# PixArt-style block: cross-attention, quantised feed-forward, windowed attention, routed expert feed-forward

A Trainium2 kernel in raw Bass, and a series of changes to it. Each change is traced through the code, then its result is given.

The kernel keeps one hand-written instruction stream per engine, and each stream loops `for i in range(-1, B + 3)`, calling stage functions at batch offsets such as `i + 1`, `i - 1` and `i - 3`, so several batches are in flight. Keys and queries are split into three bf16 terms, stacked over 96 partitions of `kst` and `qst` through DRAM, and extended by rows for the delta terms, the ones and the negated maxima. PE writes scores to PSUM, DVE takes maxima, ACT takes exponentials, and later stages run the quantised feed-forward and the windowed attention. Temporary buffers such as `nat_f`, `qw_a`, `eb3` and `kst` lie inside `W`, which the expert weights later fill. Only semaphore counts and each engine's program order arrange the work.

## The kernel

This version passes the check below. Parts that the changes do not touch are left out, as marked.

~~~python
import concourse.bass as bass
from concourse import mybir
from contextlib import ExitStack, nullcontext
def pixart_block(nc, A, out):
    fp32 = mybir.dt.float32
    bf16 = mybir.dt.bfloat16
    i32 = mybir.dt.int32
    ALU = mybir.AluOpType
    ACT = mybir.ActivationFunctionType
    X = mybir.AxisListType.X
    B, T, D = A["x"].shape
    L = A["ctx_1024"].shape[1]
    NH, DK = 16, 16
    KT = 3
    LT = L // KT
    DC = D // 128
    HM = NH // DC
    HG = 4
    NG = NH // HG
    F0 = A["w1T"].shape[1] // DC
    M0 = F0 // 128
    NE, _, F1 = A["L1_ffn_W1"].shape
    M1 = F1 // 128
    FB = F1 + D
    NT = B * T
    NB = NT // 128 + NE - 1
    SURE = -(-NT // 128)
    TERMS = [(0, 0), (0, 1), (0, 2), (1, 0), (1, 1), (2, 0)]
    KS = 16 * len(TERMS)
    KD = KS + 3
    KX = KD + 3
    MAGIC = 12582912.0
    EPS = 1e-5
    QMAX = 127.0
    ctx = ExitStack()
    with ctx:
        def sb(name, shape, dt=fp32):
            return ctx.enter_context(nc.sbuf_tensor(name, shape, dt))
        def sem(name):
            return ctx.enter_context(nc.semaphore(name))
        def dram(name, shape, dt=fp32):
            return nc.dram_tensor(name, shape, dt).ap()
# ... lines 43 to 50 left out
        XW = 2 * D + 2
        d_xs = dram("d_xs", [NB * 128, XW])
        EW = DC * F1 + M1 * D
        W = sb("W", [128, NE, EW])
        late = W[:, :, :].rearrange("p e n -> p (e n)")
        LATE0 = 3 * EW
        taken = [LATE0]
        def carve(words):
            a = taken[0]
            taken[0] += words
            assert taken[0] <= (NE - 1) * EW
            return late[:, a:a + words]
        kst = [carve(NH * L // 2).bitcast(bf16).rearrange("p (h l) -> p h l", h=NH) for _ in range(2)]
        qst = [carve(NH * T // 2).bitcast(bf16).rearrange("p (h t) -> p h t", h=NH) for _ in range(2)]
        pexp = [carve(KT * HG * T).rearrange("p (k n) -> p k n", k=KT) for _ in range(2)]
        vaug = [carve(KT * NH * 32).rearrange("p (k h c) -> p k h c", k=KT, h=NH) for _ in range(2)]
        kf = carve(DC * L).rearrange("p (m l) -> p m l", m=DC)
        kr = carve(DC * L).rearrange("p (m l) -> p m l", m=DC)
        kt3 = carve(3 * DC * L // 2).bitcast(bf16).rearrange("p (m t l) -> p m t l", t=3, m=DC)
        nat_f = [W[:, 2, i * 2048:(i + 1) * 2048] for i in range(2)]
        qw_a = [W[:, 1, i * 2048:(i + 1) * 2048] for i in range(2)]
        eb3 = W[0:NE, 0, 2048:2048 + 3 * FB // 2].bitcast(bf16).rearrange("e (t f) -> e t f", t=3)
        WqT = sb("WqT", [128, DC, DC, 128])
        WkT = sb("WkT", [128, DC, DC, 128])
        WvT = sb("WvT", [128, DC, D])
# ... lines 76 to 80 left out
        C_ID, C_BQ, C_BK, C_BV, C_CW, C_CB, C_WR, C_TAU, C_BO, C_BR, C_END = CONST_COLS
# ... lines 82 to 96 left out
        expo = sb("expo", [128, 1])
        wsum = sb("wsum", [128, 2])
        wscl = sb("wscl", [128, 2, 2])
        spare = kst[1][0:B].rearrange("p h l -> p (h l)")
        prep8 = spare[:, 0:12 * L].bitcast(fp32).rearrange("p (k l) -> p k l", k=6)
        prepb = spare[:, 12 * L:15 * L].rearrange("p (k l) -> p k l", k=3)
        prepi = sb("prepi", [B, 1], i32)
        prepc = sb("prepc", [B, 5])
        HOLD = 12752
        hold = sb("hold", [128, HOLD])
        used = [0]
        def hb(rows, *dims, dt=fp32):
            n = 1
            for d in dims:
                n *= d
            words = n if dt == fp32 else (n + 1) // 2
            a = used[0]
            used[0] += words
            assert used[0] <= HOLD, used[0]
            v = hold[0:rows, a:a + words]
            if dt != fp32:
                v = v.bitcast(dt)
            if len(dims) == 2:
                v = v.rearrange("p (a b) -> p a b", a=dims[0])
            if len(dims) == 3:
                v = v.rearrange("p (a b c) -> p a b c", a=dims[0], b=dims[1])
            return v
# ... lines 124 to 135 left out
        xq = hb(T, D, dt=bf16)
        xqT = hb(128, DC, T, dt=bf16)
        amc = hb(128, T)
        cxT = [None] * 4
        for n in range(4):
            cxT[(B + n) % 4] = hb(128, DC, L)
        FREE = used[0] - DC * L
        cx_t = hb(LT, KT, D)
        x2 = hb(T, D)
        zero = hb(128, D + 1)
        x3 = zero[0:T, 0:D]
        xm = hb(T, D)
        ebn = hold[0:NE, used[0]:used[0] + FB]
        msk = hb(T, 3, L)
        al = hb(T, L)
        alT = hb(LT, KT, T)
# ... lines 152 to 203 left out
        ps = ctx.enter_context(nc.psum_tensor("ps", [128, 8, 512], fp32))
# ... lines 205 to 230 left out
        c_sb = sem("c_sb")
        cnt_ps = sem("cnt_ps")
        const_loaded = sem("const_loaded")
        cxT_loaded = [sem(f"cxT_loaded{i}") for i in range(4)]
        wk_loaded = sem("wk_loaded")
        wqv_loaded = sem("wqv_loaded")
        wlate_loaded = sem("wlate_loaded")
# ... lines 238 to 263 left out
        km_made = sem("km_made")
        kr_made = sem("kr_made")
        kst_loaded = sem("kst_loaded")
        kt3_ready = sem("kt3_ready")
        lg_ready = sem("lg_ready")
        m_d = sem("m_d")
        m_e = sem("m_e")
# ... lines 271 to 358 left out
        def _(sp):
            def rows(b):
                if b >= 2:
                    sp.wait_ge(x0b_ready, b - 1)
                if b >= 1:
                    sp.wait_ge(xn0_ready, b)
                sp.dma_start(x0[b % 2][:, :], A["x"][b]).then_inc(x_loaded, 16)
            @batch
            def p_ctx(b):
                if b >= 4:
                    sp.wait_ge(v_ps, b - 3)
                    sp.wait_ge(sc_ps, b - 3)
                sp.dma_start(cxT[b % 4][:, :, :], A["ctxT"][b]).then_inc(cxT_loaded[b % 4], 16)
            @batch
            def p_rows(b):
                if b > 0:
                    rows(b)
            @batch
            def p_stackk(b):
                sp.wait_ge(kt3_ready, b + 1)
                sp.dma_start(d_k[b % 2].rearrange("m t p l -> p (m t) l"), kt3.rearrange("p m t l -> p (m t) l")).then_inc(k_written, 16)
                sp.wait_ge(k_written, 16 * (b + 1))
                if b == 1:
                    sp.wait_ge(mask_written, 16)
                if b >= 2:
                    sp.wait_ge(st_ps, 12 * (b - 1))
                src = d_k[b % 2].rearrange("m t (d h) l -> (t d) m (h l)", h=HM)
                for lo, n in ((0, 3), (48, 2), (80, 1)):
                    sp.dma_start(kst[b % 2][lo:lo + 16 * n].rearrange("p (m h) l -> p m (h l)", m=DC), src[0:16 * n]).then_inc(kst_loaded, 16)
                sp.dma_start(kst[b % 2][KS:KD], d_delta[b].unsqueeze(1).to_broadcast([3, NH, L])).then_inc(kst_loaded, 16)
            @batch
            def p_stackq(b):
# ... lines 391 to 398 left out
            def a_stack(b):
                sp.wait_ge(nmT_sb, b + 1)
                sp.dma_start(d_nm[b % 2], nmT[:, :]).then_inc(nm_written, 16)
                sp.wait_ge(nm_written, 16 * (b + 1))
                sp.dma_start(qst[b % 2][KD:KX].rearrange("p h t -> p (h t)"), d_nm[b % 2].rearrange("(t h) n -> t (h n)", t=3)).then_inc(nm_loaded, 16)
            @batch
            def u_cx(b):
                if b >= 1:
                    sp.wait_ge(c_ps, b)
                sp.dma_start(cx_t[:, :, :], A["ctx_1024"][b].rearrange("(k p) d -> p k d", p=LT)).then_inc(cxt_loaded, 16)
            @batch
            def u_mask(b):
                if b == 0:
                    sp.wait_ge(mask_written, 16)
                    sp.wait_ge(eb_made, 1)
                if b >= 1:
                    sp.wait_ge(al_ready, b)
                sp.dma_start(msk[:, :, :], d_mask[b].partition_broadcast(T).rearrange("t (k l) -> t k l", k=3)).then_inc(msk_loaded, 16)
# ... lines 417 to 425 left out
            @batch
            def w_mask(b):
                if b == 0:
                    sp.wait_ge(gauss_made, 1)
                    sp.dma_start(d_mask, prep8[:, 3:6, :].rearrange("b k l -> b (k l)")).then_inc(mask_written, 16)
            @batch
            def w_eb(b):
                if b == 0:
                    sp.wait_ge(eb_made, 1)
                    sp.dma_start(d_eb.rearrange("t e f -> e t f"), eb3).then_inc(eb_written, 16)
                    sp.wait_ge(eb_written, 16)
                    sp.wait_ge(filled, 4)
                    n = NB * XW // (D + 1)
                    sp.dma_start(d_xs.rearrange("(p j) w -> p (j w)", p=128).rearrange("p (n w) -> p n w", n=n),
                                 zero.unsqueeze(1).to_broadcast([128, n, D + 1])).then_inc(zeroed, 16)
            rows(0)
            p_ctx(0)
            sp.dma_start(WkT[:, :, :, :], A["WkT"]).then_inc(wk_loaded, 16)
            sp.dma_start(prep8[:, 0, :], A["fside_BxS2_0"]).then_inc(prep_loaded, 16)
            sp.dma_start(prepc[:, 0:1], A["condB_pt"].unsqueeze(1)).then_inc(win_loaded, 16)
            sp.dma_start(prepi[:, :], A["_lenS2"].unsqueeze(1)).then_inc(win_loaded, 16)
            for i, n in enumerate(("w1T", "w2T")):
                sp.dma_start(nat_f[i], A[n]).then_inc(f_loaded, 16)
            sp.wait_ge(delta_made, 1)
            sp.dma_start(d_delta, prepb[:, :, :]).then_inc(delta_written, 16)
            sp.wait_ge(delta_written, 16)
            sp.wait_ge(filled, 2)
            for i in range(-1, B + 3):
                if i < 2:
                    p_ctx(i + 2)
                if i >= 3:
                    p_ctx(i + 1)
                w_eb(i)
                p_rows(i + 2)
                u_mask(i - 1)
                a_stack(i)
                p_stackk(i + 1)
                u_store(i - 2)
                w_mask(i + 1)
                p_stackq(i + 1)
                u_cx(i - 1)
            sp.wait_ge(x2_ready, B)
            sp.wait_ge(eb_written, 16)
            sp.dma_start(ebt, d_eb.rearrange("t e f -> (t e) f")).then_inc(ebt_loaded, 16)
            sp.wait_ge(x3_stored, 16 * (B - 1))
# ... lines 471 to 487 left out
        def _(pe):
            def mm(o, l, r, start, stop):
                return pe.matmul(o, lhsT=l, rhs=r, start=start, stop=stop, skip_group_check=True)
            def tr(o, i, ident):
                n = i.shape[0]
                return pe.transpose(o, i, ident[0:n, 0:n])
            @batch
            def w_sum(b):
                if b == 0:
                    pe.wait_ge(ones_made, 1)
                    pe.wait_ge(wsum_made, 2)
                    mm(pU[:, 0:2], onesf[:, :], wsum[:, :], True, True).then_inc(prep_ps, 1)
            @batch
            def w_bo(b):
                if b == 0:
                    pe.wait_ge(wlate_loaded, 16 * 3)
                    for k in range(DC):
                        last = mm(pU[0:T, 0:D], bv[:, k:k + 1].to_broadcast([128, T]), WoT[:, k, :], k == 0, k == DC - 1)
                    last.then_inc(prep_ps, 1)
            @batch
            def p_cxT(b):
                if b == 0:
                    pe.wait_ge(const_loaded, 16)
                if b >= 1:
                    pe.wait_ge(q_evac, b)
# ... lines 513 to 519 left out
            def p_k(b):
                if b == 0:
                    pe.wait_ge(wk_loaded, 16)
                pe.wait_ge(cxT_loaded[b % 4], 16 * (b // 4 + 1))
                pe.wait_ge(xn0T_sb, b + 1)
                for m in range(DC):
                    for k in range(DC):
                        last = mm(pAB[:, m, 0:L], WkT[:, k, m, :], cxT[b % 4][:, k, :], k == 0, k == DC - 1)
                last.then_inc(k_ps, 1)
            @batch
            def p_vq(b):
                if b == 0:
                    pe.wait_ge(wqv_loaded, 32)
                pe.wait_ge(k_evac, b + 1)
                for t in range(KT):
                    for k in range(DC):
                        last = mm(pAB[0:LT, t // 2, (t % 2) * D:(t % 2) * D + D], cxT[b % 4][:, k, LT * t:LT * t + LT],
                                  WvT[:, k, :], k == 0, k == DC - 1)
                last.then_inc(v_ps, 1)
                for m in range(DC):
                    for k in range(DC):
                        last = mm(pAB[:, 1, D + T * m:D + T * m + T], WqT[:, k, m, :], xn0T[:, k, :], k == 0, k == DC - 1)
                last.then_inc(q_ps, 1)
            @batch
            def a_scores(b, h):
                if h == 0:
                    pe.wait_ge(kst_loaded, 64 * (b + 1))
                    pe.wait_ge(qst_loaded, 96 * (b + 1))
                if b >= 1 and h < 3:
                    pe.wait_ge(exp_done, KT * NG * b - 2 + h)
                if h >= 3:
                    pe.wait_ge(mx_done, NH * b + h - 2)
                mm(pS[h % 3][0:T, 0:L], qst[b % 2][0:KD, h, :], kst[b % 2][0:KD, h, :], True, True).then_inc(s_ps, 1)
            @batch
            def a_max(b):
                pe.wait_ge(nm_ready, b + 1)
                if b >= 1:
                    pe.wait_ge(o_evac, b)
                tr(pOb[0:3 * NH, 0:T], nm[:, :, :].rearrange("p t h -> p (t h)"), idb).then_inc(nmT_ps, 1)
            @batch
            def a_scoresT(b, g):
# ... lines 561 to 590 left out
            def t_onT(b):
                pe.wait_ge(on_ready, b + 1)
                for k in range(DC):
                    last = tr(pC[:, T * k:T * k + T], on[:, 128 * k:128 * k + 128], idf)
                last.then_inc(onT_ps, 1)
            @batch
            def t_oproj(b):
                pe.wait_ge(onT_sb, b + 1)
                for k in range(DC):
                    last = mm(pC[0:T, 0:D], onT[:, k, :], WoT[:, k, :], k == 0, k == DC - 1)
                last.then_inc(oproj_ps, 1)
            @batch
            def t_xqT(b):
                pe.wait_ge(xq_ready, b + 1)
                for k in range(DC):
                    tr(pCb[:, T * k:T * k + T], xq[:, 128 * k:128 * k + 128], idb)
                mm(pC[:, 128:128 + T], onesf[0:T, :], dg[:, :], True, True).then_inc(xqT_ps, 1)
            @batch
            def t_h(b, half):
# ... lines 610 to 620 left out
            def t_amcT(b):
                pe.wait_ge(amc_ready, b + 1)
                tr(pC[0:T, 0:128], amc[:, :], idf).then_inc(amcT_ps, 1)
            @batch
            def t_dg2(b):
                pe.wait_ge(dg2_ready, b + 1)
                mm(pC[:, 128:128 + T], onesf[0:T, :], dg[:, :], True, True).then_inc(dg2_ps, 1)
            @batch
            def t_down(b):
# ... lines 630 to 644 left out
            def u_t(b):
                pe.wait_ge(xn2T_sb, b + 1)
                for m in range(DC):
                    for k in range(DC):
                        last = mm(pU[:, T * m:T * m + T], Wa[:, k, 128 * m:128 * m + 128], xn2T[:, k, :], k == 0, k == DC - 1)
                last.then_inc(t_ps, 1)
            @batch
            def u_sc(b):
                pe.wait_ge(t_sb, b + 1)
                for k in range(DC):
                    last = mm(pU[0:T, 0:L], tT[:, k, :], cxT[b % 4][:, k, :], k == 0, k == DC - 1)
                last.then_inc(sc_ps, 1)
            @batch
            def u_alT(b):
                pe.wait_ge(al_ready, b + 1)
                for t in range(KT):
                    last = tr(pU[0:LT, T * t:T * t + T], al[:, LT * t:LT * t + LT], idf)
                last.then_inc(alT_ps, 1)
            @batch
            def u_c(b):
                pe.wait_ge(alT_sb, b + 1)
                pe.wait_ge(cxt_loaded, 16 * (b + 1))
                for m in range(DC):
                    for t in range(KT):
                        last = mm(pU[:, T * m:T * m + T], cx_t[:, t, 128 * m:128 * m + 128], alT[:, t, :], t == 0, t == KT - 1)
                last.then_inc(c_ps, 1)
# ... lines 671 to 688 left out
            for i in range(-1, B + 3):
# ... lines 690 to 702 left out
                t_oproj(i - 2)
                p_k(i)
                a_scores(i - 1, 3)
                w_bo(i - 1)
                w_sum(i)
                for n in range(4, 8):
                    a_scores(i - 1, n)
                p_vq(i)
                a_scores(i - 1, 8)
                t_xqT(i - 2)
                u_alT(i - 3)
                a_scores(i - 1, 9)
                a_scores(i - 1, 10)
# ... lines 716 to 731 left out
                u_router(i - 3)
            pe.wait_ge(filled, 1)
            pe.wait_ge(m_oh, 1)
            pe.wait_ge(x2_ready, B)
# ... lines 736 to 799 left out
        def _(act):
            def copy(dst, src):
                return act.activation(dst, src, ACT.Copy)
            def load_expert(e):
                act.dma_start(W[:, e, 0:DC * F1].rearrange("p (k f) -> p k f", k=DC),
                              A["L1_ffn_W1"][e].rearrange("(k p) f -> p k f", p=128)).then_inc(w_loaded, 16)
                act.dma_start(W[:, e, DC * F1:EW].rearrange("p (m d) -> p m d", m=M1),
                              A["L1_ffn_W2"][e].rearrange("(m p) d -> p m d", p=128)).then_inc(w_loaded, 16)
            act.dma_start(consts[:, :], A["consts"]).then_inc(const_loaded, 16)
            for i, (n, cols) in enumerate((("L1_ffn_b1", slice(0, F1)), ("L1_ffn_b2", slice(F1, FB)))):
                act.dma_start(ebn[:, cols], A[n]).then_inc(eb_loaded, 16)
            act.dma_start(WqT[:, :, :, :], A["WqT"]).then_inc(wqv_loaded, 16)
            act.dma_start(WvT[:, :, :], A["WvT"]).then_inc(wqv_loaded, 16)
# ... lines 813 to 815 left out
            @batch
            def w_gauss(b):
                if b == 0:
                    act.wait_ge(mask_made, 1)
                    act.activation(prep8[:, 5, :], prep8[:, 2, :], ACT.Exp, scale=-1.0 / 128.0).then_inc(gauss_made, 1)
            @batch
            def w_cast(b, n):
                if b == 0:
                    act.wait_ge(qclip, n + 1)
                    dst = (w1T[:, :, :].rearrange("p k f -> p (k f)"), w2T[:, :, :].rearrange("p m d -> p (m d)"))[n]
                    act.activation(dst, qw_a[n], ACT.Copy, bias=-MAGIC).then_inc(quant, 1)
            @batch
            def w_early(b):
                if b < 3:
                    if b == 0:
                        act.wait_ge(quant, 2)
                        act.wait_ge(eb_written, 16)
                    load_expert(b)
            @batch
            def w_late(b):
                if b == B - 1:
                    act.wait_ge(pv_ps, NG * B)
                    act.wait_ge(nm_loaded, 16 * B)
                    for e in range(3, NE - 1):
                        load_expert(e)
            @batch
            def w_last(b):
                if b == B - 1:
                    act.wait_ge(x2_ready, B)
                    load_expert(NE - 1)
            @batch
            def p_cxT(b):
                act.wait_ge(xn0T_ps, b + 1)
                if b >= 1:
                    act.wait_ge(q_ps, b)
                copy(xn0T[:, :, :], pAB[:, :, 384:384 + T]).then_inc(xn0T_sb, 1)
            @batch
            def p_kf(b):
                if b == 0:
                    act.wait_ge(bk4_made, 1)
                act.wait_ge(k_ps, b + 1)
                if b >= 1:
# ... lines 858 to 866 left out
            def p_km(b):
                act.wait_ge(kr_made, b + 1)
                copy(kt3[:, :, 1, :], kr).then_inc(km_made, 1)
            @batch
            def p_v(b):
                act.wait_ge(q_ps, b + 1)
                act.wait_ge(q_evac, b + 1)
                if b == 0:
                    act.wait_ge(filled, 3)
                if b >= 2:
                    act.wait_ge(pv_ps, NG * (b - 1))
                for t in range(KT):
# ... lines 879 to 882 left out
            def p_qh(b):
                act.wait_ge(q_evac, b + 1)
                if b >= 1:
                    act.wait_ge(q_written, 16 * b)
                copy(qt3[:, :, 0, :], qf[:, :, :]).then_inc(qh_made, 1)
            @batch
            def p_qm(b):
                act.wait_ge(qr_made, b + 1)
                copy(qt3[:, :, 1, :], qr[:, :, :]).then_inc(qm_made, 1)
            @batch
            def a_exp(b, g):
                for t in range(KT):
                    n = KT * g + t
                    act.wait_ge(st_ps, KT * NG * b + n + 1)
                    if b >= 1 or g >= 2:
                        act.wait_ge(pv_ps, NG * b + g - 1)
                    act.activation(pexp[g % 2][0:LT, t, :], pS[n % 3][0:LT, 0:HG * T], ACT.Exp).then_inc(exp_done, 1)
            @batch
            def t_osb(b):
# ... lines 902 to 906 left out
            def t_onT(b):
                act.wait_ge(onT_ps, b + 1)
                if b >= 1:
                    act.wait_ge(oproj_ps, b)
                copy(onT[:, :, :], pC[:, 0:DC * T].rearrange("p (k t) -> p k t", k=DC)).then_inc(onT_sb, 1)
            @batch
            def t_xqT(b):
                act.wait_ge(xqT_ps, b + 1)
                if b >= 1:
                    act.wait_ge(h_ps, 2 * b)
                if b >= 1:
                    act.wait_ge(h_evac, 2 * b)
                copy(xqT[:, :, :], pCb[:, 0:DC * T].rearrange("p (k t) -> p k t", k=DC))
                copy(stB[:, :], pC[:, 128:128 + T]).then_inc(xqT_sb, 1)
            @batch
            def t_center(b, half):
                act.wait_ge(h_evac, 2 * b + half + 1)
                if b >= 1:
                    act.wait_ge(g_made, 2 * b)
                for m in range(half * M0 // 2, (half + 1) * M0 // 2):
                    last = act.activation(yc[:, m, :], hs[:, m, 1:1 + T], ACT.Identity, bias=cb[:, m:m + 1], scale=cw[:, m, 1:2])
                last.then_inc(yc_done, 1)
# ... lines 929 to 936 left out
            def u_xn2T(b):
                act.wait_ge(xn2T_ps, b + 1)
                if b >= 1:
                    act.wait_ge(wc_ps, b)
                copy(xn2T[:, :, :], pU[:, 0:DC * T].rearrange("p (k t) -> p k t", k=DC)).then_inc(xn2T_sb, 1)
            @batch
            def u_t(b):
                act.wait_ge(t_ps, b + 1)
                if b >= 1:
                    act.wait_ge(sc_ps, b)
                copy(tT[:, :, :], pU[:, 0:DC * T].rearrange("p (k t) -> p k t", k=DC)).then_inc(t_sb, 1)
            @batch
            def u_e(b):
# ... lines 950 to 954 left out
            def u_alT(b):
                act.wait_ge(alT_ps, b + 1)
                if b >= 1:
                    act.wait_ge(c_ps, b)
                copy(alT[:, :, :], pU[0:LT, 0:KT * T].rearrange("p (k t) -> p k t", k=KT)).then_inc(alT_sb, 1)
            @batch
            def u_c(b):
                act.wait_ge(c_ps, b + 1)
                if b >= 1:
                    act.wait_ge(r_ps, b)
                copy(cT[:, :, :], pU[:, 0:DC * T].rearrange("p (k t) -> p k t", k=DC)).then_inc(c_sb, 1)
            @batch
            def u_thx(b):
                act.wait_ge(wc_ps, b + 1)
                if b >= 1:
                    act.wait_ge(x3_ready, b)
                act.activation(thx[:, :], pU[0:T, 0:D], ACT.Tanh).then_inc(thx_ready, 1)
            @batch
            def u_router(b):
                act.wait_ge(xn3T_ps, b + 1)
                copy(cT[:, :, :], pU[:, 0:DC * T].rearrange("p (k t) -> p k t", k=DC)).then_inc(xn3T_sb, 1)
            for i in range(-1, B + 3):
                t_osb(i - 2)
                w_cast(i - 1, 0)
                u_t(i - 3)
                t_onT(i - 2)
                w_last(i - 3)
                w_cast(i - 1, 1)
                w_early(i - 2)
                w_late(i - 2)
                p_cxT(i)
                u_e(i - 3)
                p_kf(i)
                p_km(i)
                t_xqT(i - 2)
                u_alT(i - 3)
                w_gauss(i)
                t_center(i - 2, 0)
                t_center(i - 2, 1)
                u_c(i - 3)
# ... lines 995 to 1000 left out
                p_qh(i)
                u_router(i - 3)
                p_qm(i)
                a_exp(i - 1, 2)
                a_exp(i - 1, 3)
                u_xn2T(i - 2)
            act.wait_ge(m_d, 1)
# ... lines 1008 to 1019 left out
        def _(pool):
# ... lines 1021 to 1027 left out
            pool.affine_select(out=tri, in_=tri, compare_op=ALU.is_gt, fill=0.0, base=0,
                               pattern=[[1, T]], channel_multiplier=-1).then_inc(filled, 1)
            @batch
            def w_fill(b, n):
                if b == 0:
                    pool.wait_ge(filled, n)
                    if n == 1:
                        pool.wait_ge(ln_rstd[0], 1)
                        for i in range(2):
                            pool.memset(kst[i][96:128, :, :], 1.0)
                            last = pool.memset(qst[i][96:128, :, :], 1.0)
                    if n == 2:
                        for i in range(2):
                            last = pool.memset(vaug[i][:, :, :, :], 1.0)
                    if n == 3:
                        last = pool.memset(zero, 0.0)
                    last.then_inc(filled, 1)
                    pool.wait_ge(filled, n + 1)
            @batch
            def w_eb(b, n):
                if b == 0:
                    if n == 0:
                        pool.wait_ge(eb_loaded, 32)
                        pool.tensor_copy(eb3[:, 0, :], ebn).then_inc(eb_step, 1)
                    if n == 1:
                        pool.wait_ge(eb_step, 1)
                        pool.tensor_tensor(ebn, ebn, eb3[:, 0, :], ALU.subtract).then_inc(eb_step, 1)
                    if n == 2:
                        pool.wait_ge(eb_step, 2)
                        pool.tensor_copy(eb3[:, 1, :], ebn).then_inc(eb_step, 1)
                    if n == 3:
                        pool.wait_ge(eb_step, 3)
                        pool.tensor_tensor(eb3[:, 2, :], ebn, eb3[:, 1, :], ALU.subtract).then_inc(eb_made, 1)
            @batch
            def rstd_of(b, which):
                pool.wait_ge(ln_in[which], b + 1)
                pool.tensor_tensor(rstd[:, which:which + 1], ve[:, which:which + 1], expo[0:T, :], ALU.pow)\
                    .then_inc(ln_rstd[which], 1)
            @batch
            def p_kr(b):
                pool.wait_ge(kh_made, b + 1)
                if b >= 1:
                    pool.wait_ge(km_made, b)
                pool.tensor_tensor(kr, kf, kt3[:, :, 0, :], ALU.subtract).then_inc(kr_made, 1)
            @batch
            def p_kl(b):
                pool.wait_ge(km_made, b + 1)
                pool.tensor_tensor(kt3[:, :, 2, :], kr, kt3[:, :, 1, :], ALU.subtract).then_inc(kt3_ready, 1)
            @batch
            def p_qr(b):
                pool.wait_ge(qh_made, b + 1)
                if b >= 1:
                    pool.wait_ge(qm_made, b)
                pool.tensor_tensor(qr[:, :, :], qf[:, :, :], qt3[:, :, 0, :], ALU.subtract).then_inc(qr_made, 1)
            @batch
            def p_ql(b):
                pool.wait_ge(qm_made, b + 1)
                pool.tensor_tensor(qt3[:, :, 2, :], qr[:, :, :], qt3[:, :, 1, :], ALU.subtract).then_inc(qt3_ready, 1)
            @batch
            def p_x0b(b):
                if b == 0:
                    pool.wait_ge(bo_made, 1)
                pool.wait_ge(xn0_ready, b + 1)
                if b >= 2:
                    pool.wait_ge(x1_done, b - 1)
                pool.tensor_tensor(x0b[b % 2][:, :], x0[b % 2][:, :], bo_b[:, :], ALU.add).then_inc(x0b_ready, 1)
            @batch
            def u_x3(b):
                if b == 0:
                    pool.wait_ge(zeroed, 16)
                pool.wait_ge(thx_ready, b + 1)
                if b >= 1:
                    pool.wait_ge(x3_stored, 16 * b)
                pool.tensor_tensor(x3, x2[:, :], thx[:, :], ALU.add).then_inc(x3_ready, 1)
            for i in range(-1, B + 3):
                u_x3(i - 3)
                w_fill(i, 2)
                w_fill(i, 3)
                rstd_of(i - 3, 3)
                p_qr(i)
                rstd_of(i + 1, 0)
                p_ql(i)
                rstd_of(i - 2, 2)
                rstd_of(i - 1, 1)
                for n in range(0, 4):
                    w_eb(i, n)
                w_fill(i + 1, 1)
                p_kr(i + 1)
                p_kl(i + 1)
                p_x0b(i)
            pool.wait_ge(x2_ready, B)
            pool.iota(w8, [[0, B], [-1, NE]], base=NE, channel_multiplier=0, allow_small_or_imprecise_dtypes=True)
            pool.iota(thr, [[0, NE], [128, NB - NE + 1]], base=0, channel_multiplier=0, allow_small_or_imprecise_dtypes=True)
            pool.iota(jix, [[1, NB], [0, NE - 1]], base=0, channel_multiplier=0, allow_small_or_imprecise_dtypes=True)
# ... lines 1122 to 1142 left out
        def _(dve):
            steps = [0]
            def step(ins):
                steps[0] += 1
                ins.then_inc(dve_step, 1)
                dve.wait_ge(dve_step, steps[0])
            def tt(o, a, b, op):
                return dve.tensor_tensor(o, a, b, op)
            def ts(o, a, s1, s2, op0, op1):
                return dve.tensor_scalar(o, a, s1, s2, op0, op1)
            dve.wait_ge(prep_loaded, 16)
            step(ts(prep8[:, 2, :], prep8[:, 0, :], 0.25, None, ALU.mult, ALU.bypass))
            step(dve.tensor_copy(prepb[:, 0, :], prep8[:, 2, :]))
            step(tt(prep8[:, 2, :], prep8[:, 2, :], prepb[:, 0, :], ALU.subtract))
            step(dve.tensor_copy(prepb[:, 1, :], prep8[:, 2, :]))
            tt(prepb[:, 2, :], prep8[:, 2, :], prepb[:, 1, :], ALU.subtract).then_inc(delta_made, 1)
            dve.wait_ge(const_loaded, 16)
            dve.tensor_copy(idb[:, :], idf).then_inc(idents, 1)
            ts(bk4[:, :], bk, 0.25, None, ALU.mult, ALU.bypass).then_inc(bk4_made, 1)
            @batch
            def w_mask(b):
                if b == 0:
                    dve.wait_ge(win_loaded, 32)
                    dve.wait_ge(iota_made, 1)
                    dve.wait_ge(delta_made, 1)
                    step(dve.tensor_copy(prepc[:, 1:2], prepi[:, :]))
                    step(ts(prepc[:, 2:3], prepc[:, 0:1], 16.0, 0.0, ALU.subtract, ALU.max))
                    step(ts(prepc[:, 3:4], prepc[:, 0:1], 16.0, prepc[:, 1:2], ALU.add, ALU.min))
                    step(ts(prep8[:, 3, :], prep8[:, 1, :], prepc[:, 2:3], None, ALU.is_ge, ALU.bypass))
                    step(dve.scalar_tensor_tensor(prep8[:, 3, :], prep8[:, 1, :], prepc[:, 3:4], prep8[:, 3, :], ALU.is_le, ALU.mult))
                    step(ts(prep8[:, 4, :], prep8[:, 3, :], 1.0, 1e9, ALU.subtract, ALU.mult))
                    step(ts(prep8[:, 2, :], prep8[:, 1, :], prepc[:, 0:1], None, ALU.subtract, ALU.bypass))
                    tt(prep8[:, 2, :], prep8[:, 2, :], prep8[:, 2, :], ALU.mult).then_inc(mask_made, 1)
            @batch
            def w_sum(b, i):
                if b == 0 and i < 2:
                    dve.wait_ge(f_loaded, 32)
                    dve.tensor_reduce(wsum[:, i:i + 1], nat_f[i], X, ALU.add, apply_absolute_value=True).then_inc(wsum_made, 1)
                if b == 0 and i == 2:
                    dve.wait_ge(prep_ps, 1)
                    step(ts(wscl[:, 0, :], pU[:, 0:2], 1.0 / (F0 * D), 1e-5, ALU.mult, ALU.max))
                    dve.reciprocal(wscl[:, 1, :], wscl[:, 0, :]).then_inc(wscl_made, 1)
            @batch
            def w_bo(b):
                if b == 0:
                    dve.wait_ge(prep_ps, 2)
                    tt(bo_b[:, :], bo_b[:, :], pU[0:T, 0:D], ALU.add).then_inc(bo_made, 1)
            @batch
            def w_quant(b, i, part):
                if b == 0:
                    if part == 0:
                        dve.wait_ge(wscl_made, 1)
                        step(ts(qw_a[i], nat_f[i], wscl[:, 1, i:i + 1], MAGIC, ALU.mult, ALU.add))
                    if part == 1:
                        ts(qw_a[i], qw_a[i], MAGIC + 1.0, MAGIC - 1.0, ALU.min, ALU.max).then_inc(qclip, 1)
            def ln_stats(x, which):
                step(dve.bn_stats(bst[:, which, :], x))
                step(dve.bn_aggr(mv[:, which, :], bst[:, which, :]))
                ts(ve[:, which:which + 1], mv[:, which, 1:2], EPS, None, ALU.add, ALU.bypass).then_inc(ln_in[which], 1)
            def ln(x, which, b, o):
                dve.wait_ge(ln_rstd[which], b + 1)
                return ts(o, x, mv[:, which, 0:1], rstd[:, which:which + 1], ALU.subtract, ALU.mult)
            @batch
# ... lines 1206 to 1209 left out
            def p_ln(b):
                if b >= 1:
                    dve.wait_ge(xn0T_ps, b)
                ln(x0[b % 2][:, :], 0, b, xn0[:, :]).then_inc(xn0_ready, 1)
# ... lines 1214 to 1223 left out
            def a_max(b, h):
                dve.wait_ge(s_ps, NH * b + h + 1)
                dve.tensor_reduce(mx[:, h:h + 1], pS[h % 3][0:T, 0:L], X, ALU.max).then_inc(mx_done, 1)
            @batch
# ... lines 1228 to 1258 left out
            def t_x1(b):
                dve.wait_ge(oproj_ps, b + 1)
                dve.wait_ge(x0b_ready, b + 1)
                tt(x1[:, :], pC[0:T, 0:D], x0b[b % 2][:, :], ALU.add).then_inc(x1_done, 1)
                dve.wait_ge(x1_done, b + 1)
                ln_stats(x1[:, :], 1)
            @batch
            def t_xq(b):
                if b == 0:
                    dve.memset(hs[:, :, 0:1], 0.0)
                    dve.memset(hs[:, :, T + 1:T + 2], 0.0)
                step(ln(x1[:, :], 1, b, xn[:, :]))
                step(dve.tensor_reduce(tiny[:, 4:5], xn[:, :], X, ALU.max, apply_absolute_value=True))
                quant_scale(tiny[:, 4:5], 0, 1.0, 0, b)
                step(ts(xn[:, :], xn[:, :], tiny[:, 0:1], MAGIC, ALU.mult, ALU.add))
                ts(xq[:, :], xn[:, :], MAGIC, QMAX, ALU.subtract, ALU.min)
                if b >= 1:
                    dve.wait_ge(dg2_ps, b)
                ts(dg[:, :], idf[0:T, 0:T], tiny[:, 1:2], None, ALU.mult, ALU.bypass).then_inc(xq_ready, 1)
# ... lines 1278 to 1312 left out
            def t_q2(b):
                dve.wait_ge(amcT_ps, b + 1)
                step(dve.tensor_reduce(tiny[:, 5:6], pC[0:T, 0:128], X, ALU.max))
                quant_scale(tiny[:, 5:6], 10, 0.5, 1, b)
                ts(dg[:, :], idf[0:T, 0:T], tiny[:, 10:11], None, ALU.mult, ALU.bypass).then_inc(dg2_ready, 1)
            @batch
            def t_hq(b):
                dve.wait_ge(dg2_ps, b + 1)
                if b >= 1:
                    dve.wait_ge(f_ps, b)
                step(tt(th, th, pC[:, 128:128 + T].unsqueeze(1).to_broadcast([128, M0, T]), ALU.mult))
                ts(hq, th, MAGIC, MAGIC, ALU.add, ALU.subtract).then_inc(hq_ready, 1)
            @batch
            def t_x2(b):
# ... lines 1327 to 1342 left out
            def u_sc(b):
                dve.wait_ge(sc_ps, b + 1)
                dve.wait_ge(msk_loaded, 16 * (b + 1))
                if b >= 1:
                    dve.wait_ge(e_ready, b)
                step(tt(scr, pU[0:T, 0:L], msk[:, 0, :], ALU.mult))
                step(tt(scr, scr, msk[:, 1, :], ALU.add))
                step(dve.tensor_reduce(tiny[:, 6:7], scr, X, ALU.max))
                ts(tiny[:, 8:9], tiny[:, 6:7], -1.0, None, ALU.mult, ALU.bypass).then_inc(sc_done, 1)
            @batch
            def u_al(b):
                dve.wait_ge(e_ready, b + 1)
                step(dve.reciprocal(tiny[:, 7:8], tiny[:, 9:10]))
                if b >= 1:
                    dve.wait_ge(alT_ps, b)
                dve.scalar_tensor_tensor(al[:, :], al[:, :], tiny[:, 7:8], msk[:, 2, :], ALU.mult, ALU.mult)\
                   .then_inc(al_ready, 1)
# ... lines 1360 to 1364 left out
            def u_ln3(b):
                ln(x3, 3, b, xm[:, :]).then_inc(xn3_ready, 1)
            @batch
            def u_lg(b):
                dve.wait_ge(r_ps, b + 1)
                tt(lgall[:, b, :], pU[0:T, 256:256 + NE], br_b[:, :], ALU.add).then_inc(lg_ready, 1)
            for i in range(-1, B + 3):
                t_x2(i - 3)
# ... lines 1373 to 1378 left out
                t_x1(i - 2)
                for n in range(3, 6):
                    a_max(i - 1, n)
                for n in range(0, 3):
                    w_sum(i, n)
                w_mask(i)
                t_xq(i - 2)
                w_bo(i - 1)
                w_quant(i, 0, 0)
                u_al(i - 3)
                for n in range(6, 10):
                    a_max(i - 1, n)
                w_quant(i, 0, 1)
                a_max(i - 1, 10)
                t_h(i - 2, 0)
                for n in range(11, 14):
                    a_max(i - 1, n)
                w_quant(i, 1, 0)
                a_max(i - 1, 14)
                a_max(i - 1, 15)
                a_neg(i - 1)
# ... lines 1400 to 1410 left out
                u_ln3(i - 3)
                t_hq(i - 2)
                p_ln(i + 1)
                w_quant(i, 1, 1)
                u_lg(i - 3)
            dve.wait_ge(m_iota, 1)
            step(ts(earlier, earlier, 0.0, None, ALU.is_gt, ALU.bypass))
# ... lines 1418 to 1422 left out
            def bc(x):
                return x.unsqueeze(2).to_broadcast([T, B, NE])
# ... lines 1425 to 1429 left out
            dve.tensor_copy(ohb, oh).then_inc(m_oh, 1)
            tt(m_d3, lgall[:, :, :], bc(m_g[:, 0, :]), ALU.subtract).then_inc(m_d, 1)
            dve.wait_ge(cnt_ps, 1)
            step(tt(cmp1, pC[:, B * NE:B * NE + NE].unsqueeze(2).to_broadcast([128, NE, NB - NE + 1]), thr, ALU.is_gt))
# ... lines 1434 to 1484 left out
CONST_COLS = (0, 128, 130, 132, 134, 158, 166, 182, 190, 446, 454)
_INS = ['x', 'ctx_1024', 'fside_BxS2_0', 'condB_pt', '_lenS2', 'L1_xcond_W_a', 'L1_ffn_W1', 'L1_ffn_b1', 'L1_ffn_W2', 'L1_ffn_b2']
def kernel(**inputs):
# ... lines 1488 to 1493 left out
    for name in _INS:
        a = _np.ascontiguousarray(inputs[name])
        arrays[f"in_{name}"] = a
        aps[name] = nc.dram_tensor(f"in_{name}", a.shape, _mybir.dt.from_np(a.dtype), kind="ExternalInput").ap()
    f = {n: _np.asarray(a) for n, a in inputs.items()}
    def heads(a):
        return a.reshape(2, 8, 16, -1).transpose(0, 2, 1, 3).reshape(256, -1)
    def chunks(a):
        return a.reshape(-1, 128, a.shape[-1]).transpose(1, 0, 2)
    cols = [_np.eye(128, dtype=_np.float32), chunks(heads(f["L0_xcond_bq"])), chunks(heads(f["L0_xcond_bk"])),
            chunks(f["L0_xcond_bv"].reshape(-1, 1)), chunks(f["L0_ffn_conv_w"].reshape(1024, 3)),
            chunks(f["L0_ffn_conv_b"].reshape(-1, 1)), chunks(f["L1_ffn_Wr"]), _np.tile(f["condB_tau"], (128, 1)),
            _np.tile(f["L0_xcond_bo"], (128, 1)), _np.tile(f["L1_ffn_br"], (128, 1))]
# ... lines 1507 to 1509 left out
            "WvT": chunks(f["L0_xcond_Wv"].T), "WoT": chunks(f["L0_xcond_Wo"].T), "WcT": chunks(f["L1_xcond_W_c"].T),
            "w1T": chunks(f["L0_ffn_w1"].T).reshape(128, -1), "w2T": chunks(f["L0_ffn_w2"].T).reshape(128, -1),
            "ctxT": f["ctx_1024"].transpose(0, 2, 1).reshape(8, 2, 128, 375).transpose(0, 2, 1, 3)}
    for name, a in laid.items():
        a = _np.ascontiguousarray(a)
        arrays[f"in_{name}"] = a
        aps[name] = nc.dram_tensor(f"in_{name}", a.shape, _mybir.dt.from_np(a.dtype), kind="ExternalInput").ap()
    out = nc.dram_tensor("out_x", inputs["x"].shape, _mybir.dt.float32, kind="ExternalOutput").ap()
# ... lines 1518 to 1521 left out
~~~

## The check

Each version is built for the chip and then run in the instruction-level simulator with its race detector on. The run must end, and the outputs must be finite and agree with the reference within bounds. A version can fail by a data race (a PSUM bank conflict among them), a semaphore race, a deadlock, NaN or inf, wrong values, a read of memory that it has not written, or a refusal by the build. The simulator fills memory that was never written with NaN and refuses most reads of bytes that still belong to an earlier tile.

## Change 1, to the kernel above

~~~diff
--- before.py
+++ after.py
@@ -60,8 +60,10 @@
             taken[0] += words
             assert taken[0] <= (NE - 1) * EW
             return late[:, a:a + words]
-        kst = [carve(NH * L // 2).bitcast(bf16).rearrange("p (h l) -> p h l", h=NH) for _ in range(2)]
-        qst = [carve(NH * T // 2).bitcast(bf16).rearrange("p (h t) -> p h t", h=NH) for _ in range(2)]
+        kst32 = [carve(NH * L // 2) for _ in range(2)]
+        qst32 = [carve(NH * T // 2) for _ in range(2)]
+        kst = [t.bitcast(bf16).rearrange("p (h l) -> p h l", h=NH) for t in kst32]
+        qst = [t.bitcast(bf16).rearrange("p (h t) -> p h t", h=NH) for t in qst32]
         pexp = [carve(KT * HG * T).rearrange("p (k n) -> p k n", k=KT) for _ in range(2)]
         vaug = [carve(KT * NH * 32).rearrange("p (k h c) -> p k h c", k=KT, h=NH) for _ in range(2)]
         kf = carve(DC * L).rearrange("p (m l) -> p m l", m=DC)
@@ -264,6 +266,7 @@
         km_made = sem("km_made")
         kr_made = sem("kr_made")
         kst_loaded = sem("kst_loaded")
+        ones_loaded = sem("ones_loaded")
         kt3_ready = sem("kt3_ready")
         lg_ready = sem("lg_ready")
         m_d = sem("m_d")
@@ -434,7 +437,7 @@
                     sp.wait_ge(eb_made, 1)
                     sp.dma_start(d_eb.rearrange("t e f -> e t f"), eb3).then_inc(eb_written, 16)
                     sp.wait_ge(eb_written, 16)
-                    sp.wait_ge(filled, 4)
+                    sp.wait_ge(filled, 3)
                     n = NB * XW // (D + 1)
                     sp.dma_start(d_xs.rearrange("(p j) w -> p (j w)", p=128).rearrange("p (n w) -> p n w", n=n),
                                  zero.unsqueeze(1).to_broadcast([128, n, D + 1])).then_inc(zeroed, 16)
@@ -444,12 +447,14 @@
             sp.dma_start(prep8[:, 0, :], A["fside_BxS2_0"]).then_inc(prep_loaded, 16)
             sp.dma_start(prepc[:, 0:1], A["condB_pt"].unsqueeze(1)).then_inc(win_loaded, 16)
             sp.dma_start(prepi[:, :], A["_lenS2"].unsqueeze(1)).then_inc(win_loaded, 16)
+            for i in range(2):
+                sp.dma_start(kst32[i][KD:KX], A["ones"][:, 0:NH * L // 2]).then_inc(ones_loaded, 16)
+                sp.dma_start(qst32[i][KS:KD], A["ones"][:, 0:NH * T // 2]).then_inc(ones_loaded, 16)
             for i, n in enumerate(("w1T", "w2T")):
                 sp.dma_start(nat_f[i], A[n]).then_inc(f_loaded, 16)
             sp.wait_ge(delta_made, 1)
             sp.dma_start(d_delta, prepb[:, :, :]).then_inc(delta_written, 16)
             sp.wait_ge(delta_written, 16)
-            sp.wait_ge(filled, 2)
             for i in range(-1, B + 3):
                 if i < 2:
                     p_ctx(i + 2)
@@ -543,6 +548,8 @@
             @batch
             def a_scores(b, h):
                 if h == 0:
+                    if b == 0:
+                        pe.wait_ge(ones_loaded, 64)
                     pe.wait_ge(kst_loaded, 64 * (b + 1))
                     pe.wait_ge(qst_loaded, 96 * (b + 1))
                 if b >= 1 and h < 3:
@@ -703,8 +710,8 @@
                 t_oproj(i - 2)
                 p_k(i)
                 a_scores(i - 1, 3)
+                w_sum(i - 1)
                 w_bo(i - 1)
-                w_sum(i)
                 for n in range(4, 8):
                     a_scores(i - 1, n)
                 p_vq(i)
@@ -872,7 +879,7 @@
                 act.wait_ge(q_ps, b + 1)
                 act.wait_ge(q_evac, b + 1)
                 if b == 0:
-                    act.wait_ge(filled, 3)
+                    act.wait_ge(filled, 2)
                 if b >= 2:
                     act.wait_ge(pv_ps, NG * (b - 1))
                 for t in range(KT):
@@ -1030,19 +1037,14 @@
             @batch
             def w_fill(b, n):
                 if b == 0:
-                    pool.wait_ge(filled, n)
-                    if n == 1:
-                        pool.wait_ge(ln_rstd[0], 1)
-                        for i in range(2):
-                            pool.memset(kst[i][96:128, :, :], 1.0)
-                            last = pool.memset(qst[i][96:128, :, :], 1.0)
+                    pool.wait_ge(filled, n - 1)
                     if n == 2:
                         for i in range(2):
                             last = pool.memset(vaug[i][:, :, :, :], 1.0)
                     if n == 3:
                         last = pool.memset(zero, 0.0)
                     last.then_inc(filled, 1)
-                    pool.wait_ge(filled, n + 1)
+                    pool.wait_ge(filled, n)
             @batch
             def w_eb(b, n):
                 if b == 0:
@@ -1111,7 +1113,6 @@
                 rstd_of(i - 1, 1)
                 for n in range(0, 4):
                     w_eb(i, n)
-                w_fill(i + 1, 1)
                 p_kr(i + 1)
                 p_kl(i + 1)
                 p_x0b(i)
@@ -1379,21 +1380,20 @@
                 t_x1(i - 2)
                 for n in range(3, 6):
                     a_max(i - 1, n)
-                for n in range(0, 3):
-                    w_sum(i, n)
-                w_mask(i)
                 t_xq(i - 2)
+                w_sum(i - 1, 2)
                 w_bo(i - 1)
-                w_quant(i, 0, 0)
+                w_quant(i - 1, 0, 0)
+                w_quant(i - 1, 0, 1)
                 u_al(i - 3)
                 for n in range(6, 10):
                     a_max(i - 1, n)
-                w_quant(i, 0, 1)
                 a_max(i - 1, 10)
                 t_h(i - 2, 0)
                 for n in range(11, 14):
                     a_max(i - 1, n)
-                w_quant(i, 1, 0)
+                w_quant(i - 1, 1, 0)
+                w_quant(i - 1, 1, 1)
                 a_max(i - 1, 14)
                 a_max(i - 1, 15)
                 a_neg(i - 1)
@@ -1411,7 +1411,9 @@
                 u_ln3(i - 3)
                 t_hq(i - 2)
                 p_ln(i + 1)
-                w_quant(i, 1, 1)
+                w_mask(i)
+                w_sum(i, 0)
+                w_sum(i, 1)
                 u_lg(i - 3)
             dve.wait_ge(m_iota, 1)
             step(ts(earlier, earlier, 0.0, None, ALU.is_gt, ALU.bypass))
@@ -1510,6 +1512,7 @@
             "WvT": chunks(f["L0_xcond_Wv"].T), "WoT": chunks(f["L0_xcond_Wo"].T), "WcT": chunks(f["L1_xcond_W_c"].T),
             "w1T": chunks(f["L0_ffn_w1"].T).reshape(128, -1), "w2T": chunks(f["L0_ffn_w2"].T).reshape(128, -1),
             "ctxT": f["ctx_1024"].transpose(0, 2, 1).reshape(8, 2, 128, 375).transpose(0, 2, 1, 3)}
+    laid["ones"] = _np.full((3, 3000), 0x3F803F80, _np.uint32).view(_np.float32)
     for name, a in laid.items():
         a = _np.ascontiguousarray(a)
         arrays[f"in_{name}"] = a
~~~

The change loads the ones rows of `kst` and `qst` by DMA from a new input instead of Pool memsets, renumbers `filled`, and runs `w_sum`, `w_mask` and `w_quant` later. Two things are to be checked: whether ACT's `w_cast` wait on `qclip` can be met before the later `p_cxT` signals `xn0T_sb`, and whether every `kst` and `qst` row that a matmul reads is written first.

ACT in iteration 1 runs `w_cast(i - 1, 0)`, which waits for `qclip` at 1, ahead of `p_cxT(i)`, which brings `xn0T_sb` to 2. DVE's `w_quant(i - 1, 0, 0)` stands behind `w_sum(i - 1, 2)` and its wait for `prep_ps`. PE adds `prep_ps` in `w_sum(i - 1)`, behind `p_k(1)`, which waits for `xn0T_sb` at 2. That is a closed circle, but in iteration 1.

Of the rows that lost their memset, those that must hold ones are `qst` 96 to 98 and `kst` 99 to 101. Four new transfers write them and bring `ones_loaded` to the 64 that `a_scores(0, 0)` awaits. These rows are in order.

Iteration 0 stops first. ACT's `w_gauss(0)` waits for `mask_made` at 1. DVE now calls `w_mask(i)` after `p_ln(i + 1)`, and `p_ln(1)` waits for `ln_rstd[0]` at 2. Pool adds that in `rstd_of(i + 1, 0)`, behind `p_qr(0)`, which waits for `qh_made` at 1. ACT adds `qh_made` in `p_qh(0)`, behind `w_gauss(0)`. The three engines wait for one another.

Verdict: it deadlocks.

Result: the version deadlocked.

~~~text
DeadlockException: Deadlock detected!
simulate(): machine quiescent with 14 timeline(s) still parked — deadlock:
  Core 0: ACT waits for DVE, DVE waits for PL, PL waits for ACT.
  The program has branches, so an instruction said to be still to come may never run.
  Core 0: ACT is stuck at I-4356 (Activation, kernel.py:827): mask_made (Sem112) is 0 and must be >= 1. DVE I-5737 (TensorTensor, kernel.py:1151) would add 1, but comes 9 instructions after I-5719, where DVE is stuck.
  Core 0: DVE is stuck at I-5719 (TensorScalarPtr, kernel.py:1153): ln_rstd0 (Sem248) is 1 a
~~~

## Change 2, to the kernel above

~~~diff
--- before.py
+++ after.py
@@ -979,7 +979,6 @@
                 u_t(i - 3)
                 t_onT(i - 2)
                 w_last(i - 3)
-                w_cast(i - 1, 1)
                 w_early(i - 2)
                 w_late(i - 2)
                 p_cxT(i)
@@ -988,7 +987,6 @@
                 p_km(i)
                 t_xqT(i - 2)
                 u_alT(i - 3)
-                w_gauss(i)
                 t_center(i - 2, 0)
                 t_center(i - 2, 1)
                 u_c(i - 3)
@@ -1001,6 +999,9 @@
                 p_qh(i)
                 u_router(i - 3)
                 p_qm(i)
+                w_gauss(i)
+                w_cast(i - 1, 0)
+                w_cast(i - 1, 1)
                 a_exp(i - 1, 2)
                 a_exp(i - 1, 3)
                 u_xn2T(i - 2)
~~~

The change moves ACT's `w_gauss(i)` and `w_cast(i - 1, 1)` to after `p_qm(i)` and adds a `w_cast(i - 1, 0)` call between them. Two things are to be checked: whether `gauss_made` can be reached without work that SP issues after its wait in `w_mask`, and whether `quant` at 2 means that `w1T` and `w2T` are both cast and `qw_a` is free for `w_early`.

SP waits for `gauss_made` in `w_mask(i + 1)` at i = -1, with `rows(1)`, `p_ctx(1)` and `p_stackk(0)` issued before it and `p_stackq(0)` after. ACT reaches `w_gauss(0)` behind `p_qh(0)` and `p_qm(0)`. `p_qh(0)` waits for `q_evac` at 1 and skips `q_written`, which needs `b >= 1`; `p_qm(0)` waits for Pool's `qr_made`. DVE runs `w_mask(0)` before `p_ln(1)`. None of this needs `p_stackq(0)`, so `gauss_made` reaches 1.

`quant` now gets three increments in iteration 1: `w_cast(0, 0)` twice, with equal values, then `w_cast(0, 1)`. A count of 2 alone proves only `w1T`. Before `w_early(0)`, however, `a_exp(0, 3)` makes ACT wait for `st_ps` at 12, score tile 11 in `pS[2]`. Tile 8 held that slot, which the passing kernel refills only after `a_exp(0, 2)` has read it, behind the third cast. The Trainium skill, "PSUM — Partial Sum Buffer", calls ScalarE's queue strict FIFO, so `qw_a` is free by then. `xqT` is copied in iteration 2, behind all three casts, so both weights precede their first use.

Verdict: it passes the check.

Result: the version passed the check.

## Change 3, to the kernel above

~~~diff
--- before.py
+++ after.py
@@ -136,9 +136,9 @@
         xq = hb(T, D, dt=bf16)
         xqT = hb(128, DC, T, dt=bf16)
         amc = hb(128, T)
-        cxT = [None] * 4
-        for n in range(4):
-            cxT[(B + n) % 4] = hb(128, DC, L)
+        cxT = [None] * 3
+        for n in range(3):
+            cxT[(B + n) % 3] = hb(128, DC, L)
         FREE = used[0] - DC * L
         cx_t = hb(LT, KT, D)
         x2 = hb(T, D)
@@ -231,7 +231,7 @@
         c_sb = sem("c_sb")
         cnt_ps = sem("cnt_ps")
         const_loaded = sem("const_loaded")
-        cxT_loaded = [sem(f"cxT_loaded{i}") for i in range(4)]
+        cxT_loaded = sem("cxT_loaded")
         wk_loaded = sem("wk_loaded")
         wqv_loaded = sem("wqv_loaded")
         wlate_loaded = sem("wlate_loaded")
@@ -363,12 +363,10 @@
                 if b >= 1:
                     sp.wait_ge(xn0_ready, b)
                 sp.dma_start(x0[b % 2][:, :], A["x"][b]).then_inc(x_loaded, 16)
-            @batch
-            def p_ctx(b):
-                if b >= 4:
-                    sp.wait_ge(v_ps, b - 3)
-                    sp.wait_ge(sc_ps, b - 3)
-                sp.dma_start(cxT[b % 4][:, :, :], A["ctxT"][b]).then_inc(cxT_loaded[b % 4], 16)
+                if b >= 3:
+                    sp.wait_ge(v_ps, b - 2)
+                    sp.wait_ge(sc_ps, b - 2)
+                sp.dma_start(cxT[b % 3][:, :, :], A["ctxT"][b]).then_inc(cxT_loaded, 16)
             @batch
             def p_rows(b):
                 if b > 0:
@@ -439,7 +437,6 @@
                     sp.dma_start(d_xs.rearrange("(p j) w -> p (j w)", p=128).rearrange("p (n w) -> p n w", n=n),
                                  zero.unsqueeze(1).to_broadcast([128, n, D + 1])).then_inc(zeroed, 16)
             rows(0)
-            p_ctx(0)
             sp.dma_start(WkT[:, :, :, :], A["WkT"]).then_inc(wk_loaded, 16)
             sp.dma_start(prep8[:, 0, :], A["fside_BxS2_0"]).then_inc(prep_loaded, 16)
             sp.dma_start(prepc[:, 0:1], A["condB_pt"].unsqueeze(1)).then_inc(win_loaded, 16)
@@ -451,10 +448,6 @@
             sp.wait_ge(delta_written, 16)
             sp.wait_ge(filled, 2)
             for i in range(-1, B + 3):
-                if i < 2:
-                    p_ctx(i + 2)
-                if i >= 3:
-                    p_ctx(i + 1)
                 w_eb(i)
                 p_rows(i + 2)
                 u_mask(i - 1)
@@ -520,11 +513,11 @@
             def p_k(b):
                 if b == 0:
                     pe.wait_ge(wk_loaded, 16)
-                pe.wait_ge(cxT_loaded[b % 4], 16 * (b // 4 + 1))
+                pe.wait_ge(cxT_loaded, 16 * (b + 1))
                 pe.wait_ge(xn0T_sb, b + 1)
                 for m in range(DC):
                     for k in range(DC):
-                        last = mm(pAB[:, m, 0:L], WkT[:, k, m, :], cxT[b % 4][:, k, :], k == 0, k == DC - 1)
+                        last = mm(pAB[:, m, 0:L], WkT[:, k, m, :], cxT[b % 3][:, k, :], k == 0, k == DC - 1)
                 last.then_inc(k_ps, 1)
             @batch
             def p_vq(b):
@@ -533,7 +526,7 @@
                 pe.wait_ge(k_evac, b + 1)
                 for t in range(KT):
                     for k in range(DC):
-                        last = mm(pAB[0:LT, t // 2, (t % 2) * D:(t % 2) * D + D], cxT[b % 4][:, k, LT * t:LT * t + LT],
+                        last = mm(pAB[0:LT, t // 2, (t % 2) * D:(t % 2) * D + D], cxT[b % 3][:, k, LT * t:LT * t + LT],
                                   WvT[:, k, :], k == 0, k == DC - 1)
                 last.then_inc(v_ps, 1)
                 for m in range(DC):
@@ -652,7 +645,7 @@
             def u_sc(b):
                 pe.wait_ge(t_sb, b + 1)
                 for k in range(DC):
-                    last = mm(pU[0:T, 0:L], tT[:, k, :], cxT[b % 4][:, k, :], k == 0, k == DC - 1)
+                    last = mm(pU[0:T, 0:L], tT[:, k, :], cxT[b % 3][:, k, :], k == 0, k == DC - 1)
                 last.then_inc(sc_ps, 1)
             @batch
             def u_alT(b):
~~~

The change cuts `cxT` to three slots, counts all their loads on one semaphore `cxT_loaded`, and issues each load from `rows` instead of `p_ctx`. Two things are to be checked: whether `cxT_loaded` at `16 * (b + 1)` proves that the load of batch `b` has landed, and whether the `sc_ps` wait in `rows` can be met without transfers that SP issues after it, such as `a_stack`.

Every `cxT` load adds 16 to the one `cxT_loaded`. `rows(1)` waits for `xn0_ready`, which needs no `cxT` load, so load 1 can leave while load 0 is in flight. The Trainium skill, "DMA: Bandwidth & Descriptors", states that a later transfer's early engine completions can fill an earlier one's count. A count of 16 alone therefore does not prove load 0. That holds no engine; the next point stops SP under any timing.

At i = 1, `p_rows(i + 2)` calls `rows(3)`, which waits for `sc_ps` at 1. PE's `u_sc(0)` needs `t_sb` from ACT's `u_t(0)`, which needs PE's `u_t(0)`, which needs `xn2T_sb` from ACT's `u_xn2T(0)`. ACT runs that in iteration 2 behind `a_exp(1, 3)`, which waits for `st_ps` up to 24.

`ACT.Exp` there has no bias, so the maxima enter batch 1's scores through `qst[1][KD:KX]`, which `a_stack(1)` loads. SP issues `a_stack(1)` after `p_rows(3)` in that same iteration. SP waits, through PE and ACT, for its own later transfer.

Verdict: it deadlocks.

Result: the version deadlocked.

~~~text
DeadlockException: Deadlock detected!
simulate(): machine quiescent with 51 timeline(s) still parked — deadlock:
  core 0 I-120: parked on SemWait { wait: SyncWait { sync_type: semaphore, id: 190, ant_name: Some("sc_ps"), wait_mode: sem_ge_imm, wait_value: Some(1), wait_reg: None }, receive_overhead_ns: 0 }
  core 0 I-4459: parked on SemWait { wait: SyncWait { sync_type: semaphore, id: 193, ant_name: Some("st_ps"), wait_mode: sem_ge_imm, wait_value: Some(13), wait_reg: None }, receive_overhead_ns: 4 }
  core 0 I-5397: parked on SemWait { wait: SyncWait { sync_type: semaphore, id: 107, ant_name: Some("qh_made"), wait_mode: sem_ge_imm, wait_value: Some(3), wait_reg: None }, receive_overhead_ns: 8 }
[cut]
~~~

## Change 4, to the kernel above

~~~diff
--- before.py
+++ after.py
@@ -136,9 +136,9 @@
         xq = hb(T, D, dt=bf16)
         xqT = hb(128, DC, T, dt=bf16)
         amc = hb(128, T)
-        cxT = [None] * 4
-        for n in range(4):
-            cxT[(B + n) % 4] = hb(128, DC, L)
+        cxT = [None] * 3
+        for n in range(3):
+            cxT[(B + n) % 3] = hb(128, DC, L)
         FREE = used[0] - DC * L
         cx_t = hb(LT, KT, D)
         x2 = hb(T, D)
@@ -231,7 +231,7 @@
         c_sb = sem("c_sb")
         cnt_ps = sem("cnt_ps")
         const_loaded = sem("const_loaded")
-        cxT_loaded = [sem(f"cxT_loaded{i}") for i in range(4)]
+        cxT_loaded = [sem(f"cxT_loaded{i}") for i in range(3)]
         wk_loaded = sem("wk_loaded")
         wqv_loaded = sem("wqv_loaded")
         wlate_loaded = sem("wlate_loaded")
@@ -363,12 +363,10 @@
                 if b >= 1:
                     sp.wait_ge(xn0_ready, b)
                 sp.dma_start(x0[b % 2][:, :], A["x"][b]).then_inc(x_loaded, 16)
-            @batch
-            def p_ctx(b):
-                if b >= 4:
-                    sp.wait_ge(v_ps, b - 3)
-                    sp.wait_ge(sc_ps, b - 3)
-                sp.dma_start(cxT[b % 4][:, :, :], A["ctxT"][b]).then_inc(cxT_loaded[b % 4], 16)
+                if b >= 3:
+                    sp.wait_ge(v_ps, b - 2)
+                    sp.wait_ge(sc_ps, b - 2)
+                sp.dma_start(cxT[b % 3][:, :, :], A["ctxT"][b]).then_inc(cxT_loaded[b % 3], 16)
             @batch
             def p_rows(b):
                 if b > 0:
@@ -439,7 +437,6 @@
                     sp.dma_start(d_xs.rearrange("(p j) w -> p (j w)", p=128).rearrange("p (n w) -> p n w", n=n),
                                  zero.unsqueeze(1).to_broadcast([128, n, D + 1])).then_inc(zeroed, 16)
             rows(0)
-            p_ctx(0)
             sp.dma_start(WkT[:, :, :, :], A["WkT"]).then_inc(wk_loaded, 16)
             sp.dma_start(prep8[:, 0, :], A["fside_BxS2_0"]).then_inc(prep_loaded, 16)
             sp.dma_start(prepc[:, 0:1], A["condB_pt"].unsqueeze(1)).then_inc(win_loaded, 16)
@@ -451,10 +448,6 @@
             sp.wait_ge(delta_written, 16)
             sp.wait_ge(filled, 2)
             for i in range(-1, B + 3):
-                if i < 2:
-                    p_ctx(i + 2)
-                if i >= 3:
-                    p_ctx(i + 1)
                 w_eb(i)
                 p_rows(i + 2)
                 u_mask(i - 1)
@@ -520,11 +513,11 @@
             def p_k(b):
                 if b == 0:
                     pe.wait_ge(wk_loaded, 16)
-                pe.wait_ge(cxT_loaded[b % 4], 16 * (b // 4 + 1))
+                pe.wait_ge(cxT_loaded[b % 3], 16 * (b // 3 + 1))
                 pe.wait_ge(xn0T_sb, b + 1)
                 for m in range(DC):
                     for k in range(DC):
-                        last = mm(pAB[:, m, 0:L], WkT[:, k, m, :], cxT[b % 4][:, k, :], k == 0, k == DC - 1)
+                        last = mm(pAB[:, m, 0:L], WkT[:, k, m, :], cxT[b % 3][:, k, :], k == 0, k == DC - 1)
                 last.then_inc(k_ps, 1)
             @batch
             def p_vq(b):
@@ -533,7 +526,7 @@
                 pe.wait_ge(k_evac, b + 1)
                 for t in range(KT):
                     for k in range(DC):
-                        last = mm(pAB[0:LT, t // 2, (t % 2) * D:(t % 2) * D + D], cxT[b % 4][:, k, LT * t:LT * t + LT],
+                        last = mm(pAB[0:LT, t // 2, (t % 2) * D:(t % 2) * D + D], cxT[b % 3][:, k, LT * t:LT * t + LT],
                                   WvT[:, k, :], k == 0, k == DC - 1)
                 last.then_inc(v_ps, 1)
                 for m in range(DC):
@@ -652,7 +645,7 @@
             def u_sc(b):
                 pe.wait_ge(t_sb, b + 1)
                 for k in range(DC):
-                    last = mm(pU[0:T, 0:L], tT[:, k, :], cxT[b % 4][:, k, :], k == 0, k == DC - 1)
+                    last = mm(pU[0:T, 0:L], tT[:, k, :], cxT[b % 3][:, k, :], k == 0, k == DC - 1)
                 last.then_inc(sc_ps, 1)
             @batch
             def u_alT(b):
~~~

The change cuts `cxT` to three slots, each with its own `cxT_loaded` semaphore, and issues each load from `rows` instead of `p_ctx`. Two things are to be checked: whether the `v_ps` and `sc_ps` waits cover every read of a slot's former batch, and whether those waits can be met without transfers that SP issues after `p_rows`, such as `a_stack`.

Slot `b % 3` last held batch b - 3, which PE reads in `p_k`, in the value half of `p_vq` and in `u_sc`. `rows(b)` waits for `v_ps` and `sc_ps` at b - 2, so both have counted batches 0 to b - 3. `p_k(b - 3)` stands earlier on PE, where, by the Trainium skill's "TensorE: Matmul & The Clock Gate", matmuls complete in program order. A slot's next load leaves only after those reads, so `16 * (b // 3 + 1)` names one load. Slot reuse is guarded.

SP's iteration 1 runs `p_rows(3)`, then `u_mask(0)`, then `a_stack(1)`. Inside `rows(3)`, `v_ps` reaches 1 from `p_vq(0)`, but `sc_ps` at 1 needs PE's `u_sc(0)`. The chain back is `t_sb`, then `t_ps`, then `xn2T_sb`, which ACT adds in `u_xn2T(0)` at the end of iteration 2.

Just ahead of it ACT runs `a_exp(1, 2)` and `a_exp(1, 3)`, waiting for `st_ps` from 19 to 24. Their `ACT.Exp` takes no bias: batch 1's negated maxima reach the scores as `qst[1][KD:KX]`, filled by `a_stack(1)`. That transfer stands behind SP's wait, so nothing moves.

Verdict: it deadlocks.

Result: the version deadlocked.

~~~text
DeadlockException: Deadlock detected!
simulate(): machine quiescent with 51 timeline(s) still parked — deadlock:
  core 0 I-120: parked on SemWait { wait: SyncWait { sync_type: semaphore, id: 192, ant_name: Some("sc_ps"), wait_mode: sem_ge_imm, wait_value: Some(1), wait_reg: None }, receive_overhead_ns: 0 }
  core 0 I-4459: parked on SemWait { wait: SyncWait { sync_type: semaphore, id: 195, ant_name: Some("st_ps"), wait_mode: sem_ge_imm, wait_value: Some(13), wait_reg: None }, receive_overhead_ns: 4 }
  core 0 I-5397: parked on SemWait { wait: SyncWait { sync_type: semaphore, id: 107, ant_name: Some("qh_made"), wait_mode: sem_ge_imm, wait_value: Some(3), wait_reg: None }, receive_overhead_ns: 8 }
[cut]
~~~

## Change 5, to the kernel above

~~~diff
--- before.py
+++ after.py
@@ -1115,6 +1115,8 @@
                 p_kr(i + 1)
                 p_kl(i + 1)
                 p_x0b(i)
+                for n in range(0, 4):
+                    w_eb(i, n)
             pool.wait_ge(x2_ready, B)
             pool.iota(w8, [[0, B], [-1, NE]], base=NE, channel_multiplier=0, allow_small_or_imprecise_dtypes=True)
             pool.iota(thr, [[0, NE], [128, NB - NE + 1]], base=0, channel_multiplier=0, allow_small_or_imprecise_dtypes=True)
@@ -1150,15 +1152,18 @@
                 return dve.tensor_tensor(o, a, b, op)
             def ts(o, a, s1, s2, op0, op1):
                 return dve.tensor_scalar(o, a, s1, s2, op0, op1)
-            dve.wait_ge(prep_loaded, 16)
-            step(ts(prep8[:, 2, :], prep8[:, 0, :], 0.25, None, ALU.mult, ALU.bypass))
-            step(dve.tensor_copy(prepb[:, 0, :], prep8[:, 2, :]))
-            step(tt(prep8[:, 2, :], prep8[:, 2, :], prepb[:, 0, :], ALU.subtract))
-            step(dve.tensor_copy(prepb[:, 1, :], prep8[:, 2, :]))
-            tt(prepb[:, 2, :], prep8[:, 2, :], prepb[:, 1, :], ALU.subtract).then_inc(delta_made, 1)
-            dve.wait_ge(const_loaded, 16)
-            dve.tensor_copy(idb[:, :], idf).then_inc(idents, 1)
-            ts(bk4[:, :], bk, 0.25, None, ALU.mult, ALU.bypass).then_inc(bk4_made, 1)
+            @batch
+            def w_small(b):
+                if b == 0:
+                    dve.wait_ge(const_loaded, 16)
+                    dve.tensor_copy(idb[:, :], idf).then_inc(idents, 1)
+                    ts(bk4[:, :], bk, 0.25, None, ALU.mult, ALU.bypass).then_inc(bk4_made, 1)
+                    dve.wait_ge(prep_loaded, 16)
+                    step(ts(prep8[:, 2, :], prep8[:, 0, :], 0.25, None, ALU.mult, ALU.bypass))
+                    step(dve.tensor_copy(prepb[:, 0, :], prep8[:, 2, :]))
+                    step(tt(prep8[:, 2, :], prep8[:, 2, :], prepb[:, 0, :], ALU.subtract))
+                    step(dve.tensor_copy(prepb[:, 1, :], prep8[:, 2, :]))
+                    tt(prepb[:, 2, :], prep8[:, 2, :], prepb[:, 1, :], ALU.subtract).then_inc(delta_made, 1)
             @batch
             def w_mask(b):
                 if b == 0:
@@ -1379,12 +1384,10 @@
                 t_x1(i - 2)
                 for n in range(3, 6):
                     a_max(i - 1, n)
-                for n in range(0, 3):
-                    w_sum(i, n)
-                w_mask(i)
                 t_xq(i - 2)
-                w_bo(i - 1)
-                w_quant(i, 0, 0)
+                w_sum(i - 1, 2)
+                w_quant(i - 1, 0, 0)
+                w_quant(i - 1, 0, 1)
                 u_al(i - 3)
                 for n in range(6, 10):
                     a_max(i - 1, n)
~~~

The change puts DVE's opening preparation into `w_small`, edits the loop's `w_sum`, `w_mask`, `w_bo` and `w_quant` calls, and adds a `w_eb` loop at the end of Pool's iteration. Two things are to be checked: whether `delta_made`, `idents`, `wsum_made`, `mask_made` and `bo_made` reach every count waited for, and whether `eb3` holds the three bias terms whenever SP reads it after `eb_made`.

`w_small` is defined, but the diff adds no call to it, so `delta_made` and `idents` stay at 0 while SP waits for `delta_made` at 1 before its loop. DVE's calls `w_sum(i, n)`, `w_mask(i)` and `w_bo(i - 1)` are deleted, and `w_sum(i - 1, 2)` adds no `wsum_made`. `wsum_made`, `mask_made` and `bo_made` stay at 0 too.

Pool's iteration 0 would run `w_eb(0, 0)` to `w_eb(0, 3)` twice. The first pass raises `eb_made`; the second copies `ebn`, by then a remainder, over `eb3[:, 0, :]`. The bias terms are spoiled.

Neither fault holds DVE on its way to a third. The older line `w_quant(i, 0, 1)` still stands after the `range(6, 10)` loop and acts at i = 0; the printed calls ahead of it there carry negative batches. Its `ts(qw_a[i], qw_a[i], ...)` has no wait. The write of `qw_a[0]`, `w_quant(i - 1, 0, 0)`, now falls in iteration 1. DVE therefore reads `W[:, 1, 0:2048]` unwritten, which is refused on the spot, while stalled engines make a deadlock only once nothing can run.

Verdict: it reads memory that it has not written, or goes out of bounds.

Result: the version read memory that it had not written, or went out of bounds.

~~~text
RuntimeError: Attempt to read data for sbuf tensor W (id: 6) accessed memory that's uninitialized
~~~
